# A change to a kernel

A Trainium2 kernel in Tile. Each change is traced through the code before it is run; then its result is given, and at the end why.

## The inputs

From the reference program:

~~~python
kernel_name = 'mk_macaron_d2_jaxref_r8_cc1d8a'
~~~

The reference program's inputs, by name, type and shape:

~~~text
L0_attn_in_features: float32 [8, 512, 128]
L0_attn_W_q: float32 [128, 128]
L0_attn_W_k: float32 [128, 128]
L0_attn_W_v: float32 [128, 128]
L0_attn_W_o: float32 [128, 128]
L0_ffn_router_w: float32 [128, 8]
L0_ffn_router_b: float32 [8]
L0_ffn_W1: float32 [8, 128, 512]
L0_ffn_b1: float32 [8, 512]
L0_ffn_W2: float32 [8, 512, 128]
L0_ffn_b2: float32 [8, 128]
L1_attn_rms_mix_w: float32 [128]
L1_attn_rms_ffn_w: float32 [128]
L1_attn_Wg: float32 [128, 128]
L1_attn_bg: float32 [128]
L1_attn_Wv: float32 [128, 128]
L1_attn_bv: float32 [128]
L1_attn_Wd: float32 [128, 128]
L1_attn_bd: float32 [128]
L1_attn_W_gate: float32 [384, 128]
L1_attn_W_up: float32 [384, 128]
L1_attn_W_out: float32 [128, 384]
L1_ffn_weight: float32 [128, 128]
L1_ffn_bias: float32 [128]
~~~

## The kernel

This version passes the check below. Parts that the changes do not touch are left out, as marked.

~~~python
from contextlib import ExitStack
from itertools import islice
import concourse.bass as bass
import concourse.tile as tile
from concourse import mybir
from concourse.bass import ts
from concourse._compat import with_exitstack
F32 = mybir.dt.float32
BF16 = mybir.dt.bfloat16
I32 = mybir.dt.int32
AF = mybir.ActivationFunctionType
ALU = mybir.AluOpType
AX = mybir.AxisListType
PSUM = bass.MemoryType.PSUM
P = 128
S = 512
NT = S // P
NE = 8
NFC = 4
NH, DK = 16, 8
NR = 4
# ... lines 22 to 28 stand in the diff
    return 2 * n * S // TW + NE - 1
NTX = tiles_of(SIZES[-1])
# ... lines 31 to 36 stand in the diff
C_TILE = C_TRI + P
C_RESET = {}
C_MASK = C_TILE + NTX * NE
for n in SIZES:
    C_RESET[n] = C_MASK
    C_MASK += NE * n * NT
# ... lines 43 to 57 stand in the diff
    tc: tile.TileContext,
    x: bass.AP,
    wexp: bass.AP,
    rw: bass.AP,
    rb: bass.AP,
    wattn: bass.AP,
    wmix: bass.AP,
    wout: bass.AP,
    vecs: bass.AP,
    bq: bass.AP,
    wq8: bass.AP,
    consts: bass.AP,
    rope: bass.AP,
    future: bass.AP,
    out: bass.AP,
):
    nc = tc.nc
    nb = x.shape[1] // S
    assert nb == 8
    scale = 1.0 / float(DK) ** 0.5
    cpool = ctx.enter_context(tc.tile_pool(name="const", bufs=1))
    xpool = ctx.enter_context(tc.tile_pool(name="xs", bufs=1))
    wk = ctx.enter_context(tc.tile_pool(name="wk", bufs=2))
    small = ctx.enter_context(tc.tile_pool(name="small", bufs=4))
    rt = ctx.enter_context(tc.tile_pool(name="rt", bufs=2))
    dram = ctx.enter_context(tc.tile_pool(name="dram", bufs=1, space=bass.MemoryType.DRAM))
    p_ps = ctx.enter_context(tc.tile_pool(name="p_ps", bufs=6, space=PSUM))
    p_sm = ctx.enter_context(tc.tile_pool(name="p_sm", bufs=2, space=PSUM))
    X = []
    for b in range(nb):
        xt = xpool.tile([P, NT, P], F32, tag=f"x{b}", name=f"x{b}")
        X.append(xt)
    def load_x(b):
        nc.sync.dma_start(
            out=X[b], in_=x[:, ts(b, S)].rearrange("p (t d) -> p t d", t=NT)
        )
    def const(name, ap, dtype=F32, eng=None):
        t = cpool.tile(list(ap.shape), dtype, tag=name, name=name)
        (eng or nc.sync).dma_start(out=t, in_=ap)
        return t
    ctx.enter_context(tc.manual_schedule())
    load_x(0)
    cst = const("cst", consts)
    load_x(1)
    rw_s = const("rw_s", rw)
    rb_s = cpool.tile([P, NE], F32, tag="rb_s", name="rb_s")
    nc.sync.dma_start(out=rb_s, in_=rb.partition_broadcast(P))
    load_x(2)
    ident = cst[:, C_ID : C_ID + P]
# ... lines 107 to 113 stand in the diff
    ones = cpool.tile([P, P], F32, tag="ones", name="ones")
    nc.gpsimd.memset(ones, 1.0)
    rows_in, rows_out = [], []
    for g in range(2):
        n = max(tiles_of(len(gs[g])) for gs in GROUPS.values()) * TW
        rows_in.append(dram.tile([n, P], F32, tag=f"rows_in{g}", name=f"rows_in{g}"))
        rows_out.append(dram.tile([n, P], F32, tag=f"rows_out{g}", name=f"rows_out{g}"))
    def clear_rows(g):
        n = rows_in[g].shape[0]
        nc.sync.dma_start(
            out=rows_in[g].rearrange("(n p) c -> p n c", p=P),
            in_=zero.unsqueeze(1).to_broadcast([P, n // P, P]),
        )
    clear_rows(0)
    for b in range(3, nb):
        load_x(b)
    def const_tile(name, ap, dtype=F32):
        return cpool.tile(list(ap.shape), dtype, tag=name, name=name)
    rest_of_consts = {}
    for name, ap, dtype in (
        ("rope", rope, F32), ("wattn", wattn, F32), ("future", future, F32),
        ("vec", vecs, F32), ("wq8", wq8, F32), ("wmix", wmix, F32), ("wout", wout, F32),
    ):
        rest_of_consts[name] = (const_tile(f"{name}_s", ap, dtype), ap)
# ... lines 138 to 150 stand in the diff
        vpad.append(cpool.tile([P, NT * NH, 32], F32, tag=f"vpad{k}", name=f"vpad{k}"))
    def clear_for_attention():
        for t in nstat:
            nc.gpsimd.memset(t, 0.0)
            yield
        for t in vpad:
            nc.gpsimd.memset(t, 0.0)
            yield
            nc.gpsimd.memset(t[:, :, DK : DK + 1], 1.0)
            yield
        nc.gpsimd.tensor_scalar_mul(half_bq, half_bq, 0.5)
        nc.gpsimd.tensor_scalar_mul(half_vec[:, 0:1], vec_s[:, V_BG : V_BG + 1], 0.5)
        nc.gpsimd.tensor_scalar_mul(half_vec[:, 1:2], vec_s[:, V_BD : V_BD + 1], 0.5)
        yield
    cos, sin = rope_s[:, 0:S], rope_s[:, S : 2 * S]
    wq_t, wqs_t, wk_t, wks_t, wv_t, wo_t = (wattn_s[:, ts(i, P)] for i in range(6))
    def bank(name):
        return p_ps.tile([P, S], F32, tag="ps", name=name)
    def wide(name, dtype=F32):
        return wk.tile([P, E_ALL], dtype, tag="wide", name=name, bufs=NWIDE)
    def psum_row(name):
        return p_sm.tile([P, S], F32, tag="sm", name=name)
    def turned(src, name):
        tp = psum_row(f"tp_{name}")
        for t in range(NT):
            nc.tensor.transpose(tp[:, ts(t, P)], src[:, t, :], ident)
        return tp
# ... lines 178 to 205 stand in the diff
        u = wk.tile([P, NT, P], F32, tag=tag, name=f"{tag}_{name}", bufs={"um": 5, "u": 2, "xn": 4}[tag])
        for t in range(NT):
            nc.scalar.activation(
                u[:, t, :], src[:, t, :], AF.Identity,
                scale=rs[:, t : t + 1], bias=nb_[:, t : t + 1],
            )
        return u
    def by_feature(src, name, scale=None, tag="uT"):
        tp = turned(src, name)
        ut = wk.tile([P, S], F32, tag=tag, name=f"uT_{name}")
        if scale is None:
            nc.scalar.copy(ut, tp)
        else:
            nc.scalar.activation(ut, tp, AF.Copy, scale=scale)
        return ut
    def bcast(t, n):
        return t.unsqueeze(2).to_broadcast([P, t.shape[1], n])
    def first_of_max(l, name):
        GT = l.shape[1]
        rank = expert_rank[:, 0:GT, :]
        m = rt.tile([P, GT], F32, tag="rt_m", name=f"m_{name}")
        nc.vector.tensor_reduce(m, l, AX.X, ALU.max)
        k = rt.tile([P, GT, NE], F32, tag="rt_k", name=f"k_{name}", bufs=1)
        nc.vector.tensor_tensor(k, l, bcast(m, NE), ALU.is_equal)
        nc.vector.tensor_tensor(k, k, rank, ALU.mult)
        km = rt.tile([P, GT], F32, tag="rt_km", name=f"km_{name}")
        nc.vector.tensor_reduce(km, k, AX.X, ALU.max)
        oh = rt.tile([P, GT, NE], F32, tag="rt_oh", name=f"oh_{name}")
        nc.vector.tensor_tensor(oh, rank, bcast(km, NE), ALU.is_equal)
# ... lines 235 to 238 left out
                ins.ins, o.ins.name,
                mybir.DependencyInfo(mybir.DependencyClass.Sync, mybir.DependencyReason.DATA),
                reason="rows",
            )
    def unordered(ins, key):
        tc.declare_no_dep(ins.ins, group=key, reason="rows of their own")
        tc.add_to_no_dep_group(key, ins.ins)
        return ins
    groups = {}
    done = set()
    def moe_front(s, g):
        name = f"{s}_{g}"
        bs = GROUPS[s][g]
# ... lines 252 to 278 stand in the diff
        yield
        both = rt.tile([P, GT, NE], F32, tag="rt_b", name=f"both_{name}", bufs=1)
        nc.vector.tensor_tensor(both, oh1, oh2, ALU.add)
        by_expert = both.rearrange("p t e -> p e t")
        pt = psum_row(f"pt_{name}")
        in_tile = pt[:, 0 : NE * GT].rearrange("p (e t) -> p e t", e=NE)
        of_tile = pt[:, NE * GT : 2 * NE * GT]
        nc.tensor.matmul(in_tile, before, by_expert, start=True, stop=True)
        nc.tensor.matmul(
            of_tile.rearrange("p (e t) -> p e t", e=NE), ones, by_expert, start=True, stop=True
        )
# ... lines 290 to 295 stand in the diff
        nt = rt.tile([P, NE], F32, tag="rt_nt", name=f"nt_{name}")
        big = 1.5 * 2.0**23
        nc.vector.tensor_scalar(
            nt, inc3[:, :, GT - 1], 1.0 / TW, 0.5 - 0.5 / TW, ALU.mult, ALU.add
        )
        nc.vector.tensor_scalar(nt, nt, big, big, ALU.add, ALU.subtract)
        ends = rt.tile([P, NE], F32, tag="rt_en", name=f"ends_{name}")
        nc.vector.tensor_tensor_scan(ends, ones[:, 0:NE], nt, 0.0, ALU.mult, ALU.add)
        base = rt.tile([P, NE], F32, tag="rt_ba", name=f"base_{name}")
        nc.vector.tensor_tensor(base, ends, nt, ALU.subtract)
        nc.vector.tensor_scalar_mul(base, base, float(TW))
        place = rt.tile([P, NE, GT], F32, tag="rt_pl", name=f"place_{name}", bufs=1)
        pl = place.rearrange("p e t -> p (e t)")
        nc.vector.tensor_tensor(pl, inc, of_tile, ALU.subtract)
        nc.vector.tensor_tensor(place, place, in_tile, ALU.add)
# ... lines 311 to 316 stand in the diff
            nc.vector.tensor_tensor(q, oh, place.rearrange("p e t -> p t e"), ALU.mult)
            qs = rt.tile([P, GT], F32, tag="rt_qs", name=f"qs{k}_{name}")
            nc.vector.tensor_reduce(qs, q, AX.X, ALU.add)
            nc.vector.tensor_copy(at[:, k, :], qs)
        te = rt.tile([P, NTL, NE], F32, tag="rt_te", name=f"te_{name}", bufs=1)
        nc.vector.tensor_tensor(
            te[0:1], tile_no[0:1, 0:NTL], ends[0:1].unsqueeze(1).to_broadcast([1, NTL, NE]), ALU.is_ge
        )
        tn = rt.tile([P, NTL], F32, tag="rt_tn", name=f"tn_{name}", bufs=1)
        nc.vector.tensor_reduce(tn[0:1], te[0:1], AX.X, ALU.add)
        eid = rt.tile([P, NTL], I32, tag="rt_ei", name=f"eid_{name}", bufs=2)
        nc.vector.tensor_scalar_min(eid[0:1], tn[0:1], NE - 1.0)
        g1 = rt.tile([P, 2, GT], F32, tag="rt_g1", name=f"g1_{name}", bufs=2)
        nc.vector.tensor_scalar_add(g1[:, 0, :], ex, 1.0)
        nc.vector.reciprocal(g1[:, 0, :], g1[:, 0, :])
        nc.vector.tensor_scalar_mul(g1[:, 0, :], g1[:, 0, :], 0.5)
# ... lines 333 to 338 stand in the diff
                    i = n * NT + t
                    ins = nc.gpsimd.indirect_dma_start(
                        out=rows_in[g][0 : NTL * TW, :],
                        out_offset=bass.IndirectOffsetOnAxis(ap=at[:, k, i : i + 1], axis=0),
                        in_=us[n][:, t, :], in_offset=None,
# ... lines 344 to 351 stand in the diff
        T = {}
        def load(i):
            name = f"{s}_{g}_{i}"
            e = nc.sync.value_load(state["eid"][0:1, i : i + 1], min_val=0, max_val=NE - 1)
            wx = wide(f"wx_{name}")
# ... lines 357 to 363 stand in the diff
            data_from(ins, state["scattered"])
            T[i] = dict(wx=wx, xs=xs, name=name)
        def rows_turned(i):
            t = T[i]
            xp = psum_row(f"xp_{t['name']}")
            for h in range(2):
                nc.tensor.transpose(xp[:, ts(h, P)], t["xs"][:, h, :], ident)
            t["xt"] = wk.tile([P, TW], F32, tag="xt", name=f"xt_{t['name']}", bufs=3)
            nc.vector.tensor_copy(t["xt"], xp[:, 0:TW])
        def first(i):
            t = T[i]
            wx = t["wx"]
            hs = wide(f"hs_{t['name']}")[:, 0 : NFC * TW].rearrange("p (f n) -> p f n", f=NFC)
            for half in range(2):
                hp = bank(f"hp{half}_{t['name']}").rearrange("p (f n) -> p f n", f=2)
# ... lines 379 to 384 left out
                for k in range(2):
# ... lines 386 to 389 left out
                    else:
                        nc.vector.tensor_scalar(
                            hs[:, fc, :], hp[:, k, :], bias, 0.0, ALU.add, ALU.max
                        )
            t["hs"] = hs
        def second(i):
            t = T.pop(i)
            wx = t["wx"]
            yp = bank(f"yp_{t['name']}")[:, 0:TW].rearrange("p (h d) -> p h d", h=2)
            for h in range(2):
                for fc in range(NFC):
                    nc.tensor.matmul(
                        yp[:, h, :], t["hs"][:, fc, ts(h, P)],
                        wx[:, E_W2 + fc * P : E_W2 + (fc + 1) * P],
                        start=(fc == 0), stop=(fc == NFC - 1),
                    )
            yo = wk.tile([P, 2, P], F32, tag="yo", name=f"yo_{t['name']}", bufs=3)
            nc.vector.tensor_tensor(
                yo, yp, wx[:, E_B2:E_B1].unsqueeze(1).to_broadcast([P, 2, P]), ALU.add
            )
# ... lines 410 to 428 stand in the diff
        at, gates = state["at"], state["gates"]
        NTL = tiles_of(len(GROUPS[s][g]))
        for n, b in enumerate(GROUPS[s][g]):
            ys = []
            for k in range(2):
                y = wk.tile([P, NT, P], F32, tag=f"y{k}", name=f"y{k}_{s}_{b}")
                for t in range(NT):
                    i = n * NT + t
                    ins = nc.gpsimd.indirect_dma_start(
                        out=y[:, t, :], out_offset=None,
                        in_=rows_out[g][0 : NTL * TW, :],
                        in_offset=bass.IndirectOffsetOnAxis(ap=at[:, k, i : i + 1], axis=0),
# ... lines 441 to 448 stand in the diff
                    nc.vector.scalar_tensor_tensor(
                        X[b][:, t, :], ys[k][:, t, :], gates[:, k, i : i + 1], X[b][:, t, :],
                        ALU.mult, ALU.add,
                    )
            done.add((s, b))
            yield
    def attention(bs, s):
        units = [(b, r) for b in bs for r in range(NR)]
        N = len(units)
        PIECES_A = [[(3, 0)], [(2, 0), (0, 3 * P)], [(1, 0)]]
        PIECES_C = [[(0, 0)], [(1, 0), (3, 3 * P)], [(2, 0)]]
        Q = {}
        U = {}
        def roped(b, ut, w_a, w_b, n):
            pa, pb = bank(f"pa_{n}_{b}"), bank(f"pb_{n}_{b}")
            nc.tensor.matmul(pa, w_a, ut, start=True, stop=True)
            nc.tensor.matmul(pb, w_b, ut, start=True, stop=True)
            ta = wk.tile([P, S], F32, tag=f"a{0 if n == 'q' else 1}", name=f"ta_{n}_{b}")
            nc.vector.tensor_tensor(ta, pa, cos, ALU.mult)
            tb = wk.tile([P, S], F32, tag="a2", name=f"tb_{n}_{b}")
            nc.vector.tensor_tensor(tb, pb, sin, ALU.mult)
            nc.gpsimd.tensor_tensor(ta, ta, tb, ALU.add)
            return ta
        def pre(b):
            mv = moments(X[b], f"{s}_{b}")
            rs = power(mv[:, :, 1], 1e-5, f"{s}_{b}")
            yield
            u = normed_act(X[b], mv, rs, f"{s}_{b}", tag="u")
# ... lines 477 to 483 left out
            vp = psum_row(f"vp_{b}")
            for t in range(NT):
                nc.tensor.matmul(
                    vp[:, ts(t, P)], ut[:, ts(t, P)], wv_t, start=True, stop=True
                )
            v = vpad[b % 2]
            nc.scalar.copy(v[:, :, 0:DK], vp.rearrange("p (a d) -> p a d", d=DK))
            hd = wk.tile([P, NT, P], F32, tag="a3", name=f"hd_{b}")
            Q[b] = dict(q=q, k=k, v=v, hd=hd)
            yield
        def masked(n):
            b, r = units[n]
            qm = wk.tile([P, S], F32, tag="qm", name=f"qm_{b}_{r}", bufs=3)
            nc.scalar.activation(qm, Q[b]["q"], AF.Copy, scale=cst[:, C_MASK + r : C_MASK + r + 1])
            ka = wk.tile([P, S], F32, tag="ka", name=f"ka_{b}_{r}", bufs=3)
            c = C_HEAD + 2 * r
            nc.gpsimd.tensor_scalar(
                ka, Q[b]["k"], cst[:, c : c + 1], cst[:, c + 1 : c + 2], ALU.mult, ALU.add
            )
            U[n] = dict(qm=qm, ka=ka, pms={})
        def scores(sc, h, stat, mov, m, lo, hi, at, stop):
            rows = slice(32 * h, 32 * h + 32)
            nc.tensor.matmul(
# ... lines 507 to 512 stand in the diff
            c = 32 * h + DK * ((r + 1) % NR)
            for i, at in PIECES_A[p]:
                scores(sc, h, U[n]["qm"], Q[b]["k"], i, 0, (i + 1) * P, at, True)
# ... lines 516 to 522 stand in the diff
        def shifted(n):
            b, r = units[n]
            st = turned(nstat[r], f"st_{b}_{r}")
            qa = wk.tile([P, S], F32, tag="qa", name=f"qa_{b}_{r}", bufs=3)
            nc.vector.tensor_tensor(qa, U[n]["qm"], st, ALU.add)
            U[n]["qa"] = qa
        def weights(n, p, h):
            b, r = units[n]
            sc = bank(f"sb_{b}_{r}_{p}_{h}")
            for m, at in PIECES_C[p]:
                scores(sc, h, U[n]["ka"], U[n]["qa"], m, m * P, S, at, True)
            pms = U[n]["pms"]
            if (p, h // 2) not in pms:
                pms[p, h // 2] = wide(f"pm_{b}_{r}_{p}_{h // 2}")[:, 0 : 2 * S].rearrange(
                    "p (k n) -> p k n", k=2
                )
            pm = pms[p, h // 2]
            w = S if p < 2 else 2 * P
            nc.scalar.activation(pm[:, h % 2, 0:w], sc[:, 0:w], AF.Exp, scale=scale)
            if h % 2 == 1:
                for _, at in PIECES_C[p]:
                    dg = pm[:, :, at : at + P]
                    nc.gpsimd.affine_select(
# ... lines 546 to 566 stand in the diff
            av4 = avt.rearrange("p (t j d) -> p t j d", t=NT, j=4)
            rd = small.tile([P, NT, 4, 1], F32, tag="rd", name=f"rd_{b}_{r}")
            nc.vector.reciprocal(rd, av4[:, :, :, DK : DK + 1])
            hd5 = Q[b]["hd"].rearrange("p t (j r d) -> p t j r d", j=4, r=NR)
            nc.vector.tensor_tensor(
                hd5[:, :, :, r, :], av4[:, :, :, 0:DK],
                rd.to_broadcast([P, NT, 4, DK]), ALU.mult,
            )
            del U[n]
        def post(b):
            ht = wk.tile([P, S], F32, tag="uT", name=f"ht_{b}")
            nc.scalar.copy(ht, turned(Q[b]["hd"], f"hd_{b}"))
            yield
            y = psum_row(f"y_{b}")
            for t in range(NT):
                nc.tensor.matmul(
                    y[:, ts(t, P)], ht[:, ts(t, P)], wo_t, start=True, stop=True
                )
            xb = X[b].rearrange("p t d -> p (t d)")
            nc.vector.tensor_tensor(xb, xb, y, ALU.add)
            del Q[b]
            done.add((1, b))
            yield
        for _ in pre(bs[0]):
            yield
        masked(0)
        side = []
        for t in range(-4, 3 * N + 6):
            if t >= 0 and t % 12 == 0 and t // 12 + 1 < len(bs):
                side.append(pre(bs[t // 12 + 1]))
            if (t + 6) % 3 == 0 and 0 < (t + 6) // 3 < N:
                masked((t + 6) // 3)
            a, c = t + 4, t
            for h in range(4):
                if a < 3 * N:
# ... lines 602 to 614 stand in the diff
                if next(g, side) is side:
                    side.remove(g)
            yield
        for g in side:
            for _ in g:
                yield
    def quantized(src, g, name):
        am = small.tile([P, 16], F32, tag="q_am", name=f"am_{name}")[:, 0:g]
        nc.vector.tensor_reduce(am, src, AX.X, ALU.max, apply_absolute_value=True)
        sc = small.tile([P, 16], F32, tag="q_sc", name=f"sc_{name}")[:, 0:g]
        nc.vector.tensor_scalar(sc, am, 1.0 / 7.5, 1e-30, ALU.mult, ALU.max)
        rs = small.tile([P, 16], F32, tag="q_rs", name=f"rs_{name}")[:, 0:g]
        nc.vector.reciprocal(rs, sc)
        nsc = small.tile([P, 16], F32, tag="q_ns", name=f"nsc_{name}")[:, 0:g]
        nc.vector.tensor_scalar_mul(nsc, sc, -1.0)
        def work(k, dtype=F32):
            t = wk.tile([P, 16, FB], dtype, tag=f"a{k}", name=f"q{k}_{name}")
            return t[:, 0:g, :]
        def along(t):
# ... lines 634 to 639 stand in the diff
        )
        nc.vector.tensor_scalar(iz, iz, 0x40000000, 0x01000000, ALU.min, ALU.add)
        nc.vector.tensor_scalar(iv, iz, -1.0, 0x7F000000, ALU.mult, ALU.add)
        z = iz.bitcast(F32)
        nc.vector.tensor_tensor(z, y, z, ALU.mult)
        r = work(3)
# ... lines 646 to 661 stand in the diff
        rs = power(mv[:, :, 1], 1e-5, name)
        yield
        u = normed_act(X[b], mv, rs, name, tag="um")
        nc.gpsimd.tensor_tensor(
# ... lines 666 to 681 stand in the diff
        mv = moments(X[b], f"m_{b}")
        rs = power(mv[:, :, 1], 1e-5, f"m_{b}")
        yield
        u = normed_act(X[b], mv, rs, f"m_{b}", tag="um")
        r2 = small.tile([P, NT], F32, tag="r2", name=f"r2_{b}")
# ... lines 687 to 708 stand in the diff
        nc.vector.tensor_tensor_scan(
# ... lines 710 to 717 stand in the diff
        nc.vector.tensor_tensor(r2, mv[:, :, 0], mv[:, :, 0], ALU.mult)
        nc.vector.tensor_tensor(r2, r2, mv[:, :, 1], ALU.add)
# ... lines 720 to 738 stand in the diff
            for f in range(NGF):
                nc.tensor.matmul(
# ... lines 741 to 749 stand in the diff
        yield from fp6(b, 5)
        nc.sync.dma_start(
            out=out[:, ts(b, S)].rearrange("p (t d) -> p t d", t=NT), in_=X[b]
        )
# ... lines 754 to 797 stand in the diff
    theta = np.float32(10000.0) ** (-2.0 * np.arange(DK // 2, dtype=np.float32) / np.float32(DK))
    ang = pos[None, :] * theta.astype(np.float32)[:, None]
    p = np.arange(P)
    pair = (p % DK) // 2
    c = np.zeros((P, C_ALL), np.float32)
    sign = np.where(p % 2 == 0, -1, 1)[:, None]
    rope = np.concatenate([np.cos(ang)[pair], np.sin(ang)[pair] * sign], axis=1)
    c[:, C_ID : C_ID + P] = np.eye(P)
    c[:, C_WT : C_WT + GTX * NE] = np.tile(NE - np.arange(NE), GTX)
    c[:, C_TRI : C_TRI + P] = p[:, None] < p[None, :]
    for n, at in C_RESET.items():
        c[:, at : at + NE * n * NT] = np.arange(NE * n * NT) % (n * NT) != 0
    c[:, C_TILE : C_TILE + NTX * NE] = np.repeat(np.arange(NTX), NE)
    for r in range(NR):
        c[:, C_MASK + r] = (p % 32) // DK == r
        spare = p % 32 == DK * ((r + 1) % NR)
        c[:, C_HEAD + 2 * r] = ~spare
        c[:, C_HEAD + 2 * r + 1] = spare
    f = np.zeros((P, S), np.float32)
    f[:, S - P :] = np.where(p[None, :] > p[:, None], -(2.0**100), 0)
    return c, rope.astype(np.float32), f
def kernel(**inputs):
    import numpy as np
    import concourse.bacc as bacc
    from concourse.bass_utils import run_bass_kernel_spmd
# ... lines 823 to 826 left out
    wq, wk, wv, wo = (a[f"L0_attn_W_{n}"] for n in "qkvo")
# ... lines 828 to 835 left out
    given = {
        "x": x.reshape(nb, NT, P, P).transpose(2, 0, 1, 3).reshape(P, nb * S),
# ... lines 838 to 840 left out
        "wattn": np.concatenate([wq.T, wq[swap].T, wk.T, wk[swap].T, wv.T, wo.T], axis=1),
        "wmix": np.concatenate([a[n].T for n in mix], axis=1),
        "wout": a["L1_attn_W_out"].T.reshape(NGF, P, P).transpose(1, 0, 2),
        "vecs": np.stack([a[n] for n in vecs], axis=1),
        "bq": a["L1_ffn_bias"],
# ... lines 846 to 852 left out
    for name, v in given.items():
# ... lines 854 to 856 left out
        args.append(nc.dram_tensor(f"in_{name}", v.shape, dt, kind="ExternalInput").ap())
    args.append(nc.dram_tensor("out_x", (P, nb * S), F32, kind="ExternalOutput").ap())
# ... lines 859 to 862 left out
    return np.ascontiguousarray(y).reshape(nb, S, P)
~~~

## The check

Each version is built for the chip and then run in the instruction-level simulator with its race detector on. The run must end, and the outputs must be finite and agree with the reference within bounds. A version can fail by a data race, a semaphore race, a deadlock, NaN or inf, wrong values, a read of memory that it has not written, or a refusal by the build. The simulator fills memory that was never written with NaN and refuses most reads of bytes that still belong to an earlier tile. Tile gives a tile its slot at its first write; tiles of one tag take their slots in the order in which the code first writes them, while other ready work may be reordered; a deadlock over slots is found when the kernel is built.

## Change 1, to the kernel above

~~~diff
--- before.py
+++ after.py
@@ -22,7 +22,7 @@
 FB = 32
 NGF = 3
 TW = 256
-GROUPS = {0: [[0, 1, 2], [3, 4, 5, 6, 7]], 2: [[0, 1, 2, 3, 4], [5, 6, 7]]}
+GROUPS = {0: [[0, 1, 2], [3, 4, 5, 6, 7]], 2: [[0, 1, 2, 3], [4, 5, 6, 7]]}
 SIZES = sorted({len(g) for gs in GROUPS.values() for g in gs})
 GTX = SIZES[-1] * NT
 def tiles_of(n):
@@ -31,6 +31,7 @@
 E_W1, E_W2, E_B2, E_B1 = 0, NFC * P, 2 * NFC * P, 2 * NFC * P + P
 E_ALL = E_B1 + NFC
 NWIDE = 10
+AHEAD = 4
 C_ID = 0
 C_WT = C_ID + P
 C_TRI = C_WT + GTX * NE
@@ -43,15 +44,20 @@
 C_HEAD = C_MASK + NR
 C_ALL = C_HEAD + 2 * NR
 V_MIX, V_FFN, V_BG, V_BV, V_BD = range(5)
-def weave(*streams):
-    live = [[g, n, 0] for g, n in streams]
+def drive(main, *sides):
+    due = [0.0] * len(sides)
+    for _ in main:
+        for i, (g, rate) in enumerate(sides):
+            due[i] += rate
+            while due[i] >= 1.0:
+                due[i] -= 1.0
+                next(g, None)
+def finish(*gens):
+    live = list(gens)
     while live:
-        s = min(live, key=lambda v: v[2] / v[1])
-        try:
-            next(s[0])
-            s[2] += 1
-        except StopIteration:
-            live.remove(s)
+        for g in list(live):
+            if next(g, live) is live:
+                live.remove(g)
 @with_exitstack
 def kernel_body(
     ctx: ExitStack,
@@ -107,7 +113,7 @@
     expert_rank = cst[:, C_WT : C_WT + GTX * NE].rearrange("p (t e) -> p t e", e=NE)
     before = cst[:, C_TRI : C_TRI + P]
     tile_no = cst[:, C_TILE : C_TILE + NTX * NE].rearrange("p (i e) -> p i e", e=NE)
-    mhalf = cpool.tile([P, NT], F32, tag="mhalf", name="mhalf")
+    mhalf = cpool.tile([P, GTX], F32, tag="mhalf", name="mhalf")
     nc.gpsimd.memset(mhalf, -0.5)
     zero = cpool.tile([P, P], F32, tag="zero", name="zero")
     nc.gpsimd.memset(zero, 0.0)
@@ -138,13 +144,11 @@
     rope_s, wattn_s, future_s, vec_s, wq8_s, wmix_s, wout_s = (t for t, _ in rest_of_consts.values())
     half_bq = cpool.tile([P, P], F32, tag="half_bq", name="half_bq")
     half_vec = cpool.tile([P, 2], F32, tag="half_vec", name="half_vec")
-    def load_rest():
-        clear_rows(1)
-        for t, ap in rest_of_consts.values():
-            nc.sync.dma_start(out=t, in_=ap)
-        nc.sync.dma_start(out=half_bq, in_=bq.partition_broadcast(P))
+    clear_rows(1)
+    for t, ap in rest_of_consts.values():
+        nc.sync.dma_start(out=t, in_=ap)
+    nc.sync.dma_start(out=half_bq, in_=bq.partition_broadcast(P))
     nstat, vpad = [], []
-    seen = cpool.tile([P, S], F32, tag="seen", name="seen")
     for r in range(NR):
         nstat.append(cpool.tile([P, NT, P], F32, tag=f"nstat{r}", name=f"nstat{r}"))
     for k in range(2):
@@ -178,28 +182,17 @@
     def power(v, eps, name):
         rs = small.tile([P, NT], F32, tag="rs", name=f"rs_{name}")
         nc.vector.tensor_scalar_add(rs, v, eps)
-        nc.gpsimd.tensor_tensor(rs, rs, mhalf, ALU.pow)
+        nc.gpsimd.tensor_tensor(rs, rs, mhalf[:, 0:NT], ALU.pow)
         return rs
-    def moments(src, name):
+    def moments(src, name, mv=None):
         st = small.tile([P, NT, nc.vector.BN_STATS_DIM], F32, tag="bst", name=f"st_{name}")
-        mv = small.tile([P, NT, nc.vector.BN_AGGR_DIM], F32, tag="bmv", name=f"mv_{name}")
+        if mv is None:
+            mv = small.tile([P, NT, nc.vector.BN_AGGR_DIM], F32, tag="bmv", name=f"mv_{name}")
         for t in range(NT):
             nc.vector.bn_stats(out=st[:, t, :], in_=src[:, t, :])
         for t in range(NT):
             nc.vector.bn_aggr(out=mv[:, t, :], in_=st[:, t, :])
         return mv
-    def normed(src, mv, rs, name, tag="u", bufs=2):
-        u = wk.tile([P, NT, P], F32, tag=tag, name=f"{tag}_{name}", bufs=bufs)
-        for t in range(NT):
-            nc.vector.tensor_scalar(
-                u[:, t, :], src[:, t, :], mv[:, t, 0:1], rs[:, t : t + 1],
-                ALU.subtract, ALU.mult,
-            )
-        return u
-    def layernorm(b, name, **kw):
-        mv = moments(X[b], name)
-        rs = power(mv[:, :, 1], 1e-5, name)
-        return normed(X[b], mv, rs, name, **kw)
     def normed_act(src, mv, rs, name, tag="u"):
         nb_ = small.tile([P, NT], F32, tag="nbias", name=f"nb_{tag}_{name}")
         nc.vector.scalar_tensor_tensor(nb_, mv[:, :, 0], -1.0, rs, ALU.mult, ALU.mult)
@@ -252,27 +245,55 @@
         GT, NTL = len(bs) * NT, tiles_of(len(bs))
         restart = cst[:, C_RESET[len(bs)] : C_RESET[len(bs)] + NE * GT]
         lg = rt.tile([P, GT, NE], F32, tag="rt_l", name=f"lg_{name}")
-        us = []
-        for n, b in enumerate(bs):
-            while s > 0 and (s - 1, b) not in done:
-                yield
-            mv = moments(X[b], f"{s}_{b}")
-            rs = power(mv[:, :, 1], 1e-5, f"{s}_{b}")
-            yield
+        us = {}
+        def scored(n, b, mv, rs):
             u = normed_act(X[b], mv, rs, f"{s}_{b}", tag="um")
+            us[n] = u
             yield
             ut = by_feature(u, f"{s}_{b}")
             yield
             lp = psum_row(f"lp_{s}_{b}")
             for t in range(NT):
                 nc.tensor.matmul(lp[:, ts(t, NE)], ut[:, ts(t, P)], rw_s, start=True, stop=True)
+            yield
             nc.vector.tensor_tensor(
                 lg[:, ts(n, NT), :], lp[:, 0 : NT * NE].rearrange("p (t e) -> p t e", e=NE),
                 rb_s.unsqueeze(1).to_broadcast([P, NT, NE]), ALU.add,
             )
-            us.append(u)
+            yield
+        live = []
+        def step():
+            for c in list(live):
+                if next(c, live) is live:
+                    live.remove(c)
+        if s == 0:
+            mvs = rt.tile([P, GT, nc.vector.BN_AGGR_DIM], F32, tag="rt_mv", name=f"mv_{name}")
+            for n, b in enumerate(bs):
+                moments(X[b], f"{s}_{b}", mvs[:, ts(n, NT), :])
+                yield
+            rss = rt.tile([P, GT], F32, tag="rt_rs", name=f"rs_{name}")
+            nc.vector.tensor_scalar_add(rss, mvs[:, :, 1], 1e-5)
+            nc.gpsimd.tensor_tensor(rss, rss, mhalf[:, 0:GT], ALU.pow)
+            yield
+        for n, b in enumerate(bs):
+            if s == 0:
+                mv, rs = mvs[:, ts(n, NT), :], rss[:, ts(n, NT)]
+            else:
+                while (s - 1, b) not in done:
+                    step()
+                    yield
+                mv = moments(X[b], f"{s}_{b}")
+                rs = power(mv[:, :, 1], 1e-5, f"{s}_{b}")
+                step()
+                yield
+            live.append(scored(n, b, mv, rs))
+            step()
+            yield
+        while live:
+            step()
             yield
         m1, oh1 = first_of_max(lg, f"a{name}")
+        yield
         l2 = rt.tile([P, GT, NE], F32, tag="rt_l", name=f"l2_{name}")
         nc.vector.scalar_tensor_tensor(l2, oh1, -3.0e38, lg, ALU.mult, ALU.add)
         m2, oh2 = first_of_max(l2, f"b{name}")
@@ -290,6 +311,7 @@
         ex = rt.tile([P, GT], F32, tag="rt_e", name=f"ex_{name}")
         nc.vector.tensor_tensor(ex, m2, m1, ALU.subtract)
         nc.scalar.activation(ex, ex, AF.Exp)
+        yield
         inc = rt.tile([P, NE * GT], F32, tag="rt_inc", name=f"inc_{name}", bufs=1)
         nc.vector.tensor_tensor_scan(inc, restart, of_tile, 0.0, ALU.mult, ALU.add)
         inc3 = inc.rearrange("p (e t) -> p e t", e=NE)
@@ -311,6 +333,7 @@
         nc.vector.tensor_tensor(
             place, place, base.unsqueeze(2).to_broadcast([P, NE, GT]), ALU.add
         )
+        yield
         at = rt.tile([P, 2, GT], I32, tag="rt_at", name=f"at_{name}", bufs=2)
         for k, oh in enumerate((oh1, oh2)):
             q = rt.tile([P, GT, NE], F32, tag="rt_q", name=f"q{k}_{name}", bufs=1)
@@ -333,6 +356,7 @@
         nc.vector.tensor_tensor(g1[:, 1, :], ex, g1[:, 0, :], ALU.mult)
         yield
         scattered = []
+        groups[s, g] = dict(at=at, gates=g1, eid=eid, scattered=scattered, stored=[])
         for n in range(len(bs)):
             for k in range(2):
                 for t in range(NT):
@@ -344,8 +368,8 @@
                         bounds_check=NTL * TW - 1, oob_is_err=False,
                     )
                     scattered.append(unordered(ins, f"out{name}"))
-                yield
-        groups[s, g] = dict(at=at, gates=g1, eid=eid, scattered=scattered, stored=[])
+                    if t % 2 == 1:
+                        yield
     def moe_tiles(s, g):
         NTL = tiles_of(len(GROUPS[s][g]))
         state = groups[s, g]
@@ -357,7 +381,7 @@
             nc.sync.dma_start(
                 out=wx, in_=wexp[bass.ds(e, 1), :, :].rearrange("o p c -> p (o c)")
             )
-            xs = wk.tile([P, 2, P], F32, tag="xs", name=f"xs_{name}", bufs=4)
+            xs = wk.tile([P, 2, P], F32, tag="xs", name=f"xs_{name}", bufs=AHEAD + 1)
             ins = nc.sync.dma_start(
                 out=xs, in_=rows_in[g][ts(i, TW), :].rearrange("(h p) c -> p h c", p=P)
             )
@@ -410,19 +434,19 @@
             state["stored"].append(nc.sync.dma_start(
                 out=rows_out[g][ts(i, TW), :].rearrange("(h p) c -> p h c", p=P), in_=yo
             ))
-        for i in range(3):
+        for i in range(AHEAD):
             load(i)
+        yield
         rows_turned(0)
-        yield
         for i in range(NTL + 1):
             if i < NTL:
                 first(i)
             if i + 1 < NTL:
                 rows_turned(i + 1)
+            if i + AHEAD < NTL:
+                load(i + AHEAD)
             if i >= 1:
                 second(i - 1)
-            if i + 3 < NTL:
-                load(i + 3)
             yield
     def moe_combine(s, g):
         state = groups.pop((s, g))
@@ -441,8 +465,9 @@
                         bounds_check=NTL * TW - 1, oob_is_err=False,
                     )
                     data_from(ins, state["stored"])
+                    if t % 2 == 1:
+                        yield
                 ys.append(y)
-                yield
             for k in range(2):
                 for t in range(NT):
                     i = n * NT + t
@@ -507,6 +532,8 @@
                 sc[:, at : at + hi - lo], stat[rows, ts(m, P)], mov[rows, lo:hi],
                 start=True, stop=stop,
             )
+        def seen(w):
+            return wk.tile([P, S], F32, tag="seen", name="seen", bufs=3)[:, 0:w]
         def maxima(n, p, h):
             b, r = units[n]
             sc = bank(f"sa_{b}_{r}_{p}_{h}")
@@ -516,7 +543,7 @@
             for i, at in PIECES_A[p]:
                 w = (i + 1) * P
                 nc.vector.tensor_tensor_reduce(
-                    out=seen[:, 0:w], in0=sc[:, at : at + w], in1=future_s[:, S - w : S],
+                    out=seen(w), in0=sc[:, at : at + w], in1=future_s[:, S - w : S],
                     scale=-1.0, scalar=3.0e38, op0=ALU.add, op1=ALU.min,
                     accum_out=nstat[r][:, i, c : c + 1],
                 )
@@ -546,21 +573,23 @@
                         out=dg, in_=dg, pattern=[[0, 2], [1, P]],
                         compare_op=ALU.is_ge, fill=0.0, base=0, channel_multiplier=-1,
                     )
-        def values(n):
+        def values(n, p, i):
             b, r = units[n]
-            av = psum_row(f"av_{b}_{r}")
-            for p in range(3):
-                for m, at in PIECES_C[p]:
-                    for j in range(4):
-                        nc.tensor.matmul(
-                            av[32 * j : 32 * j + 32, m * P :],
-                            Q[b]["v"][:, m * NH + NR * j + r, :],
-                            U[n]["pms"][p, j // 2][:, j % 2, at : at + S - m * P],
-                            start=(m == 0), stop=(m == 2),
-                        )
-            avs = wk.tile([P, NT, P], F32, tag="a4", name=f"avs_{b}_{r}")
-            nc.scalar.copy(avs.rearrange("p t d -> p (t d)"), av)
-            U[n]["avs"] = avs
+            m, at = PIECES_C[p][i]
+            if m == 0:
+                U[n]["av"] = psum_row(f"av_{b}_{r}")
+            av = U[n]["av"]
+            for j in range(4):
+                nc.tensor.matmul(
+                    av[32 * j : 32 * j + 32, m * P :],
+                    Q[b]["v"][:, m * NH + NR * j + r, :],
+                    U[n]["pms"][p, j // 2][:, j % 2, at : at + S - m * P],
+                    start=(m == 0), stop=(m == 2),
+                )
+            if m == 2:
+                avs = wk.tile([P, NT, P], F32, tag="a4", name=f"avs_{b}_{r}")
+                nc.scalar.copy(avs.rearrange("p t d -> p (t d)"), av)
+                U[n]["avs"] = avs
         def divided(n):
             b, r = units[n]
             avt = turned(U[n]["avs"], f"avt_{b}_{r}")
@@ -602,13 +631,13 @@
                     maxima(a // 3, a % 3, h)
                 if 0 <= c < 3 * N:
                     weights(c // 3, c % 3, (h + 2) % 4)
+                if t >= 3 and t % 3 == 0 and (t - 3) // 3 < N:
+                    values((t - 3) // 3, *((0, 0), (1, 0), (1, 1), (2, 0))[h])
                 if h == 1:
                     if (t + 1) % 3 == 0 and 0 <= (t + 1) // 3 < N:
                         shifted((t + 1) // 3)
                     if t >= 4 and (t - 4) % 3 == 0 and (t - 4) // 3 < N:
                         divided((t - 4) // 3)
-            if t >= 3 and t % 3 == 0 and (t - 3) // 3 < N:
-                values((t - 3) // 3)
             if t >= 14 and (t - 2) % 12 == 0:
                 side.append(post(bs[(t - 2) // 12 - 1]))
             for g in list(side):
@@ -634,6 +663,7 @@
             return t.unsqueeze(2).to_broadcast([P, g, FB])
         y = work(0)
         nc.gpsimd.tensor_tensor(y, src, along(rs), ALU.mult)
+        yield
         iz, iv = work(1, I32), work(2, I32)
         nc.vector.tensor_scalar(
             iz, y.bitcast(I32), 0x7F800000, 0x7F800000, ALU.bitwise_xor, ALU.bitwise_and
@@ -646,16 +676,19 @@
         big = 1.5 * 2.0**23
         nc.vector.tensor_scalar(r, z, big, big, ALU.add, ALU.subtract)
         nc.gpsimd.tensor_tensor(z, r, z, ALU.subtract)
+        yield
         nc.vector.scalar_tensor_tensor(r, z, 0.5, r, ALU.is_ge, ALU.subtract)
         nc.vector.tensor_tensor(r, r, iv.bitcast(F32), ALU.mult)
         nc.gpsimd.tensor_tensor(y, r, along(nsc), ALU.mult)
+        yield
         return y
     wd_t = cpool.tile([P, P], F32, tag="wd_t", name="wd_t")
     def fp6_weight():
-        wd = quantized(wq8_s.rearrange("p (g k) -> p g k", k=FB), P // FB, "w")
+        wd = yield from quantized(wq8_s.rearrange("p (g k) -> p g k", k=FB), P // FB, "w")
         wdp = psum_row("wdp")
         nc.tensor.transpose(wdp[:, 0:P], wd.rearrange("p g k -> p (g k)"), ident)
         nc.scalar.copy(wd_t, wdp[:, 0:P])
+        yield
     def fp6(b, s):
         name = f"{s}_{b}"
         mv = moments(X[b], name)
@@ -666,16 +699,15 @@
             X[b], X[b], half_bq.unsqueeze(1).to_broadcast([P, NT, P]), ALU.add
         )
         yield
-        xd = quantized(u.rearrange("p t (g k) -> p (t g) k", k=FB), S // FB, name)
-        yield
+        xd = yield from quantized(u.rearrange("p t (g k) -> p (t g) k", k=FB), S // FB, name)
         xt = by_feature(xd.rearrange("p (t g) k -> p t (g k)", t=NT), f"xd_{name}")
         yield
         yp = psum_row(f"yp_{name}")
         for t in range(NT):
             nc.tensor.matmul(yp[:, ts(t, P)], xt[:, ts(t, P)], wd_t, start=True, stop=True)
+        yield
         xb = X[b].rearrange("p t d -> p (t d)")
         nc.vector.scalar_tensor_tensor(xb, yp, 0.5, xb, ALU.mult, ALU.add)
-        yield
     def vec(i):
         return vec_s[:, i : i + 1]
     def mix(b):
@@ -687,22 +719,22 @@
         nc.vector.tensor_tensor(r2, rs, rs, ALU.mult)
         nc.vector.tensor_tensor(r2, r2, mv[:, :, 1], ALU.mult)
         rr = power(r2, 1e-6, f"ma_{b}")
+        yield
         nc.vector.tensor_tensor(rr, rr, rs, ALU.mult)
-        yield
         xn = normed_act(X[b], mv, rr, f"m_{b}", tag="xn")
         yield
         xnt = by_feature(xn, f"xn_{b}", scale=vec(V_MIX))
         yield
         def gate(i, bias, half, n):
-            pg = psum_row(f"pg{n}_{b}")
+            pg = bank(f"pg{n}_{b}")
             nc.tensor.matmul(pg, wmix_s[:, ts(i, P)], xnt, start=True, stop=True)
             t = wk.tile([P, S], F32, tag=("qm", "ka", "qa")[i], name=f"gt{n}_{b}", bufs=3)
             nc.scalar.activation(t, pg, AF.Tanh, bias=bias, scale=half)
             return t
         d = gate(2, half_vec[:, 1:2], 0.5, "d")
         g = gate(0, half_vec[:, 0:1], 0.5, "g")
-        yield
         vv = gate(1, vec(V_BV), 1.0, "v")
+        yield
         nc.vector.tensor_scalar(d, d, 0.499, 0.5, ALU.mult, ALU.add)
         nc.vector.scalar_tensor_tensor(g, g, 1.0, vv, ALU.add, ALU.mult)
         h = wk.tile([P, NT, P], F32, tag="ka", name=f"scan_{b}", bufs=3)
@@ -710,8 +742,10 @@
             h.rearrange("p t d -> p (t d)"), d, g, 0.0, ALU.mult, ALU.add
         )
         yield
+        ht = turned(h, f"h_{b}")
+        yield
         uf = u.rearrange("p t d -> p (t d)")
-        nc.vector.scalar_tensor_tensor(uf, turned(h, f"h_{b}"), 0.5, uf, ALU.mult, ALU.add)
+        nc.vector.scalar_tensor_tensor(uf, ht, 0.5, uf, ALU.mult, ALU.add)
         nc.gpsimd.tensor_tensor(X[b], X[b], u, ALU.add)
         mv = moments(u, f"f_{b}")
         r2 = small.tile([P, NT], F32, tag="r2", name=f"r2f_{b}")
@@ -720,19 +754,23 @@
         rr = power(r2, 1e-6, f"mb_{b}")
         yield
         xf = wk.tile([P, NT, P], F32, tag="xn", name=f"xf_{b}", bufs=4)
-        nc.vector.tensor_tensor(xf, u, bcast(rr, P), ALU.mult)
+        for t in range(NT):
+            nc.scalar.activation(xf[:, t, :], u[:, t, :], AF.Copy, scale=rr[:, t : t + 1])
         yield
         xft = by_feature(xf, f"xf_{b}", scale=vec(V_FFN), tag="u")
         yield
-        sgs = []
-        for f in range(NGF):
-            pg, pu = bank(f"gt_{b}_{f}"), bank(f"up_{b}_{f}")
-            nc.tensor.matmul(pg, wmix_s[:, ts(3 + f, P)], xft, start=True, stop=True)
-            nc.tensor.matmul(pu, wmix_s[:, ts(6 + f, P)], xft, start=True, stop=True)
-            sg = wk.tile([P, S], F32, tag=("qm", "ka", "qa")[f], name=f"silu_{b}_{f}", bufs=3)
-            nc.scalar.activation(sg, pg, AF.Silu)
-            nc.vector.tensor_tensor(sg, sg, pu, ALU.mult)
-            sgs.append(sg)
+        sgs, pus = [], []
+        for f in range(NGF + 1):
+            if f > 0:
+                nc.vector.tensor_tensor(sgs[f - 1], sgs[f - 1], pus[f - 1], ALU.mult)
+            if f < NGF:
+                pg, pu = bank(f"gt_{b}_{f}"), bank(f"up_{b}_{f}")
+                nc.tensor.matmul(pg, wmix_s[:, ts(3 + f, P)], xft, start=True, stop=True)
+                nc.tensor.matmul(pu, wmix_s[:, ts(6 + f, P)], xft, start=True, stop=True)
+                sg = wk.tile([P, S], F32, tag=("qm", "ka", "qa")[f], name=f"silu_{b}_{f}", bufs=3)
+                nc.scalar.activation(sg, pg, AF.Silu)
+                sgs.append(sg)
+                pus.append(pu)
             yield
         yo = psum_row(f"yo_{b}")
         for t in range(NT):
@@ -741,9 +779,9 @@
                     yo[:, ts(t, P)], sgs[f][:, ts(t, P)], wout_s[:, f, :],
                     start=(f == 0), stop=(f == NGF - 1),
                 )
+        yield
         xb = X[b].rearrange("p t d -> p (t d)")
         nc.vector.tensor_tensor(xb, xb, yo, ALU.add)
-        yield
     def tail(b):
         yield from fp6(b, 3)
         yield from mix(b)
@@ -754,44 +792,38 @@
     def tails(bs):
         pend = list(bs)
         live = []
-        step = 6
+        step = 8
         while pend or live:
-            if pend and len(live) < 4 and step >= 6 and (2, pend[0]) in done:
+            if pend and len(live) < 4 and step >= 8 and (2, pend[0]) in done:
                 live.append(tail(pend.pop(0)))
                 step = 0
             for g in list(live):
-                try:
-                    next(g)
-                except StopIteration:
+                if next(g, live) is live:
                     live.remove(g)
             step += 1
             yield
-    def then(*gens):
-        for g in gens:
-            yield from g
-    def front(s, g):
-        return moe_front(s, g), 5 * len(GROUPS[s][g]) + 2
-    def tiles(s, g):
-        return moe_tiles(s, g), tiles_of(len(GROUPS[s][g])) + 3
-    def comb(s, g):
-        return moe_combine(s, g), 3 * len(GROUPS[s][g])
-    first_tiles = moe_tiles(0, 0)
-    weave(front(0, 0))
-    next(first_tiles)
-    load_rest()
-    weave((first_tiles, 20), front(0, 1))
+    front = moe_front(0, 0)
+    for _ in front:
+        if (0, 0) in groups:
+            break
+    second_front = moe_front(0, 1)
+    finish(front, islice(second_front, 12))
     attend = attention(list(range(nb)), 1)
-    weave(
-        tiles(0, 1),
-        (then(moe_combine(0, 0), clear_for_attention(), islice(attend, 8)), 27),
-    )
-    fp6_weight()
-    weave((islice(attend, 60), 60), comb(0, 1))
-    weave((attend, 52), (moe_front(2, 0), 52))
-    weave(tiles(2, 0), front(2, 1))
+    drive(moe_tiles(0, 0), (second_front, 2.0), (clear_for_attention(), 0.5))
+    for _ in second_front:
+        pass
+    early = moe_combine(0, 0)
+    drive(moe_tiles(0, 1), (early, 1.0), (fp6_weight(), 0.3))
+    late = moe_combine(0, 1)
+    third = moe_front(2, 0)
+    drive(attend, (late, 1.0), (third, 1.0))
+    fourth = moe_front(2, 1)
+    drive(moe_tiles(2, 0), (third, 2.0), (fourth, 2.0))
+    for _ in fourth:
+        pass
     rest = tails(GROUPS[2][0] + GROUPS[2][1])
-    weave(tiles(2, 1), (moe_combine(2, 0), 30), (islice(rest, 16), 16))
-    weave((moe_combine(2, 1), 12), (rest, 40))
+    drive(moe_tiles(2, 1), (moe_combine(2, 0), 2.0), (rest, 1.0))
+    drive(rest, (moe_combine(2, 1), 1.5))
 def _constants():
     import numpy as np
     pos = np.minimum(np.arange(S), 255).astype(np.float32)
~~~

### Trace

1. The diff, hunk by hunk.
- `GROUPS[2]` becomes 4 + 4, so `SIZES` is {3, 4, 5} and `cst` gains one reset block. `AHEAD = 4` is new.
- `weave` gives way to `drive` and `finish`.
- `mhalf` grows to [P, GTX]. `load_rest` is inlined. `seen` moves from one const tile to a `wk` tag with 3 buffers.
- `power` and `moments` are adapted, and `normed` and `layernorm` are removed.
- `moe_front`: batched moments (`rt_mv`, `rt_rs`), a `scored` pipeline that holds `lp` over a yield, `pt` held over a yield, and `groups` set before the scatters.
- `moe_tiles`: four loads ahead, `xs` with 5 buffers, the load now before `second`. `moe_combine`: finer yields.
- `values` is cut into four pieces sharing `U[n]["av"]`.
- `quantized` becomes a generator. `fp6` and `mix` hold `yp`, `ht`, `yo` and `pu` over yields. The gates use `bank`, and `xf` moves to ScalarE.
- `tails` spaces its starts by 8, and the driver is rewritten.

2. Names. `islice` is still imported and used. No printed call to `normed`, `layernorm`, `weave` or `load_rest` is left. `seen(w)` sits in the same scope as `maxima` and returns a [P, w] slice. `mhalf[:, 0:NT]` has the shape of `rs`. `C_RESET` and `_constants` both iterate over the sizes, so key 4 is filled.

3. First front. The `for` loop over `front` breaks at the first yield after `groups[0, 0]` exists, which is n=0, k=0, t=1. The front has 3·2·2 = 12 scatter yields, one of them used. Do the five `um` slots hold? `second_front` yields 5 times for moments, once for `rss`, then allocates `um` 4 to 8 in its steps 7 to 11. In `finish`, the front runs first and stands at yield r+1 in round r. `um` 6 in round 9 needs b=0 scattered (yield 4). `um` 7 in round 10 needs b=1 (yield 8). `um` 8 in round 11 needs b=2 (yield 12). Each is met, the last exactly.

4. Is `scattered` complete when tiles load? `data_from(ins, state["scattered"])` takes the list at load time. `finish` exhausts the front before `moe_tiles(0, 0)`. `for _ in second_front: pass` does so before `moe_tiles(0, 1)`. `fourth` is drained before `moe_tiles(2, 1)`. `third` has only the drive: `(1, 3)` is done near t=50 and `attend` runs to t=101. After that block the front needs about 30 steps, 16 of them scatters, so roughly 50 steps suffice.

5. Clears and weights. `moe_tiles(0, 0)` has NTL 19 and 21 yields, so the clear gets 10 steps against 9 yields. `vpad`, `nstat` and the halved biases are written before attention. `fp6_weight` gets 8 steps of the 29 rounds and has 4 yields, so `wd_t` is written.

6. Combines. `early` needs 15 steps and gets 29. `late` finishes b=3 in 5 steps and b=7 in 25, while `pre(3)` starts at t=24 and `pre(7)` at t=72. The final `drive(rest, ...)` gates each tail on `(2, b) in done`. `stored` is complete in each case because the tile generator has ended.

7. Tile pipeline. In a middle trip i, `load(i+4)` stands before `second(i-1)`. Live wide tiles: `wx` i-1 to i+4 is 6, `hs` i-1 and i is 2, so 8 of 10. `xs` holds i+1 to i+4, 4 of 5. Under a strict rotation `wx` 9 would take the slot of `wx` 4, whose reader `second(4)` is later in code. Even so, the load sits on the sync queue and `second(4)` needs nothing behind it there, so no cycle forms.

8. `values`. At t=3n+3, h = 0 to 3 give m = 0, 1, 3, 2. Start is at m=0 over all columns, and the copy follows m=2. `av[32*j : 32*j+32]` keeps the four groups in different quadrants; the Trainium skill's PSUM page gives `first_mm` a zero region of bank × quadrant. `shifted` and `divided` need other residues of t, so no `sm` tile comes between. Wide tiles in use reach 6 + 1 = 7.

9. `sm` has two slots and tails now hold rows. Steps of one tail: `yp` held 7 to 8, `ht` 14 to 15, `yo` 22 to 23, second `yp` 29 to 30; transients at 6, 11, 17, 28. Under `moe_tiles(2, 1)`, tail 0 begins in round 3, tail 1 in round 11, tail 2 in round 19. In round 24 they stand at 22, 14 and 6: `yo` and `ht` are held while `by_feature` asks for a third row. Can this lock?

10. The third row's transposes wait for the vector add that reads `yo`. That add needs only matmuls already issued before the transposes. Round 25 puts `second(22)` first in code: its yp matmuls follow the blocked transposes on TensorE, and its vector add precedes the releasing add. If every engine kept code order exactly this would be a cycle. The stated rule fixes order only within a tag and allows other ready work to move. The `yo` reader is ready, and the matmuls of `second(22)` use tag `ps`. No true dependency cycle exists, but this is the tightest place.

11. Other tail tags. `a0` carries `y` over steps 3 to 6 and 25 to 28, so two at most. `uT`, `u`, `xn`, `um` and the three gate tags stay within their counts at spacing 8. `pu` is one bank held per tail, of six. Fronts hold one `lp` or `pt` plus a transient, with the oldest coroutine reading first.

12. SBUF in bytes, per partition with 32-byte padding and `BN` dims taken as 6 and 2. X 16384. Constants 46848. `wk`: wide 46400, 39 tiles of 2048 = 79872, `xs`/`xt`/`yo` 11264, giving 137536. `small` 2176. `rt` about 9120. Total about 212064 against about 208 KiB, so it fits by under 1 KiB.

13. Legality. `xf` by ScalarE Copy with a [P, 1] scale has the form `qm` uses. The batched `pow` stays in SBUF on GpSimd. `nb_` reads `mv[:, :, 0]` from a slice of `mvs` written by `bn_aggr` beforehand. `seen` is write-only scratch, and rotating it only removes write-after-write waits.

14. Weighing. No missing writer, stale read or unordered pair was found, and arithmetic is unchanged. The riskiest new access is the third `sm` row in round 24, closed by the ready reader of `yo`; next is the thin SBUF margin, closed by the sum. The forecast is a pass, with a slot deadlock as the leading alternative.

Verdict before the run: it passes the check (chance of passing: 72 in 100).

### Result

The version deadlocked.

~~~text
DeadlockException: Deadlock detected!
Tile tp_xd_3_2_11217 (needed by I-11218, InstMatmult from kernel.py::180) is waiting for a slot of tag 'sm' of pool 'p_sm' (bufs=2); all of that tag's slots are held by tp_h_1_11212, yo_0_11199.
If the tiles on a line above must be live at the same time, raise bufs= for their tag or give some of them another tag.
  line 891, in kernel: with tile.TileContext(nc) as tc:
~~~

## Trying a fix

Step 9 already has this fault: tails spaced by 8 stand at steps 22, 14 and 6, so yo_0 and tp_h_1 hold both slots of sm while tp_xd_3_2 asks for a third. A repair must part those steps; spacing 9 does, keeping the yields.

~~~diff
--- before.py
+++ after.py
@@ -793,7 +793,7 @@
         pend = list(bs)
         live = []
-        step = 8
+        step = 9
         while pend or live:
-            if pend and len(live) < 4 and step >= 8 and (2, pend[0]) in done:
+            if pend and len(live) < 4 and step >= 9 and (2, pend[0]) in done:
                 live.append(tail(pend.pop(0)))
                 step = 0
~~~

Modulo 9 the held rows fall at 7 to 8, 5 to 6, 4 to 5 and 2 to 3, older tails reading first. At most one row is then held between rounds and two within one, so xp also finds a slot. Starts stay regular: batch 4 is combined before round 39. The a0, uT, um and gate tags stay within counts. Remaining risks are the thin SBUF total and a hidden race in the rewritten driver. Chance of passing: 85 in 100.

The patched version passed the check.

The run confirms that spacing 9 removes the slot deadlock and that no later fault fails the check; the patched version was not run on a chip. The patch cures the fault without adding a dependency, and keeps every new `yield`. It gives up starts every 8 trips, so adjacent tails share one step fewer. The cure rests on step counts: `yp`, `ht` and `yo` in `sm` stay held over a `yield`, so a later change of spacing or of yields needs a new count. Parting the steps is not the only possible repair, as "must" in the try suggests: the message also offers another tag. Moving a held row to `bank` would need a count of the six slots of `ps`.

## Why change 1 failed

The rule: by the check's text tiles of one tag are first written in code order, and a later tile needs a free slot; the permission to move other ready work does not reach the engines that `tc.manual_schedule()` keeps in code order, so there a read that is written behind work waiting for the blocked write does not come forward to free one. The parent read its tail rows before yielding, so none stayed held while another generator asked for a row.

On a chip. The build stops while the instructions are being ordered, so no program exists and nothing reaches a chip.

The trace in hindsight. Step 9 found the exact three rows and the round. Step 10 then built the cycle and dismissed it: "The `yo` reader is ready, and the matmuls of `second(22)` use tag `ps`."

It assumed that the permission for ready work to be reordered lets the build move the freeing read ahead of a blocked write in this kernel. The kernel also prints `ctx.enter_context(tc.manual_schedule())`, which no step weighed. That line is a likely reason that code order held, though the message does not say so.

The printed code sufficed to see the danger. Step 14 named this the riskiest access but closed it with "the ready reader of `yo`", which is not an ordering rule. Step 11 trusted "spacing 8" for the other tags; the same count of steps modulo the spacing, applied to `sm`, leads to the patched version.

The tail step numbers, the round numbers and the start rounds 3, 11 and 19 recount correctly.

To carry over. When a change puts a `yield` between the write and the read of a pooled tile in interleaved generators, count the tiles of that tag held at each round. If they fill the slots of the tag and one more is requested before any freeing read is written, do not count on reordering to free a slot, least of all under `manual_schedule`.
